# A change to a kernel

A Trainium2 kernel in raw Bass. Each change is traced through the code before it is run; then its result is given, and at the end why.

## The inputs

From the reference program:

~~~python
kernel_name = 'mk_conv_preact_d1_conv_nchw256_r4_664ca6'
_drawn_inputs = setup_inputs
def setup_inputs(seed: int=0):
    np.random.seed(seed)
    _w = jnp.asarray
    def _rec_inputs():
        import jax
        import jax.numpy as jnp
        _gk = jax.random.key(seed)
        x = -0.0003929 + 0.9999 * jax.random.normal(jax.random.fold_in(_gk, 1), (16, 64, 16, 16), jnp.float32)
        return x
    x = _rec_inputs()
    def _L0_conv_setup():
        import jax, jax.numpy as jnp
        import numpy as np
        HEADS = 8
        DIM_HEAD = 16
        DIM = 64
        HIDDEN = HEADS * DIM_HEAD
        EPS = 1e-05
        def group_norm(x, w, b, groups, eps=EPS):
            B, C, H, W = x.shape
            xg = x.reshape(B, groups, C // groups, H, W)
            mu = xg.mean(axis=(2, 3, 4), keepdims=True)
            var = xg.var(axis=(2, 3, 4), keepdims=True)
            xg = (xg - mu) * jax.lax.rsqrt(var + eps)
            x = xg.reshape(B, C, H, W)
            return x * w[None, :, None, None] + b[None, :, None, None]
        key = jax.random.key(seed)
        ks = jax.random.split(key, 4)
        B, H, W = (16, 16, 16)
        x = jax.random.normal(ks[0], (B, DIM, H, W), dtype=jnp.float32)
        qkv_w = jax.random.normal(ks[1], (3 * HIDDEN, DIM), dtype=jnp.float32) * 0.02
        qkv_b = jnp.zeros((3 * HIDDEN,), dtype=jnp.float32)
        out_w = jax.random.normal(ks[2], (DIM, HIDDEN), dtype=jnp.float32) * 0.02
        out_b = jnp.zeros((DIM,), dtype=jnp.float32)
        gn1_w = jnp.ones((DIM,), dtype=jnp.float32)
        gn1_b = jnp.zeros((DIM,), dtype=jnp.float32)
        gn2_w = jnp.ones((DIM,), dtype=jnp.float32)
        gn2_b = jnp.zeros((DIM,), dtype=jnp.float32)
        return {'x': x, 'gn1_w': gn1_w, 'gn1_b': gn1_b, 'qkv_w': qkv_w, 'qkv_b': qkv_b, 'out_w': out_w, 'out_b': out_b, 'gn2_w': gn2_w, 'gn2_b': gn2_b}
    _L0_conv_all = _L0_conv_setup()
    _L0_conv_in = {k: v for k, v in _L0_conv_all.items() if k in ('gn1_w', 'gn1_b', 'qkv_w', 'qkv_b', 'out_w', 'out_b', 'gn2_w', 'gn2_b')}
    del _L0_conv_all
    return {'x': x, 'L0_conv_gn1_w': _L0_conv_in['gn1_w'], 'L0_conv_gn1_b': _L0_conv_in['gn1_b'], 'L0_conv_qkv_w': _L0_conv_in['qkv_w'], 'L0_conv_qkv_b': _L0_conv_in['qkv_b'], 'L0_conv_out_w': _L0_conv_in['out_w'], 'L0_conv_out_b': _L0_conv_in['out_b'], 'L0_conv_gn2_w': _L0_conv_in['gn2_w'], 'L0_conv_gn2_b': _L0_conv_in['gn2_b']}
def setup_inputs(seed=0):
    import zlib
    import numpy as np
    out = dict(_drawn_inputs(seed))
    spreads = {'L0_conv_gn1_w': (1.0, 0.6),
     'L0_conv_gn1_b': (0.0, 0.507),
     'L0_conv_qkv_b': (0.0, 0.1),
     'L0_conv_out_b': (0.0, 0.1),
     'L0_conv_gn2_w': (1.0, 0.2),
     'L0_conv_gn2_b': (0.0, 0.1)}
    factors = {'L0_conv_qkv_w': 3.233}
    for name, (base, spread) in spreads.items():
        noise = np.random.default_rng([zlib.crc32(name.encode()), seed]).standard_normal(out[name].shape)
        drawn = base * np.exp(spread * noise) if base else spread * noise
        out[name] = jnp.asarray(drawn.astype(out[name].dtype))
    for name, factor in factors.items():
        out[name] = (out[name] * factor).astype(out[name].dtype)
    return out
~~~

## The kernel

This version passes the check below.

~~~python
import numpy as np
import concourse.bass as bass
import concourse.mybir as mybir
from contextlib import ExitStack
F32 = mybir.dt.float32
F32R = mybir.dt.float32r
ALU = mybir.AluOpType
ACT = mybir.ActivationFunctionType
AX = mybir.AxisListType
IMAGES, CHANNELS, SIDE = 16, 64, 16
PIX = SIDE * SIDE
HEADS, DIM = 8, 16
HIDDEN = HEADS * DIM
PAIRS = IMAGES // 2
P = 2 * CHANNELS
CHUNKS = PIX // 128
BLOCKS = 2 * CHUNKS
GROUPS = 32
GROUP_CH = CHANNELS // GROUPS
EPS = 1e-5
QSCALE = DIM ** -0.5
FIRST = 2
LOADS = ((0, 2), (2, 5), (5, 8))
DMA = 16
GN1_W, GN1_B, OUT_B, GN2_W, GN2_B, PARAMS = range(6)
CENTER, AVG_IMAGE, HEAD_MASK, MATRICES = range(4)
def attention_kernel(nc, x, params, weights, b_qkv, matrices, out):
    ctx = ExitStack()
    with ctx:
        def sb(name, shape, dt=F32):
            return ctx.enter_context(nc.sbuf_tensor(name, shape, dt))
        def sem(name):
            return ctx.enter_context(nc.semaphore(name))
        x_sb = sb("x_sb", [P, PAIRS, PIX])
        par_avg = sb("par_avg", [P, PARAMS + P])
        par, avg_group = par_avg[:, 0:PARAMS], par_avg[:, PARAMS:PARAMS + P]
        mats = sb("mats", [P, MATRICES, P])
        w_all = sb("w_all", [P, 3 * HIDDEN + CHANNELS])
        w_f, wo_sb = w_all[:, 0:3 * HIDDEN], w_all[:, 3 * HIDDEN:]
        w_hi = sb("w_hi", [P, 3 * HIDDEN], F32R)
        w_lo = sb("w_lo", [P, 3 * HIDDEN], F32R)
        brow = sb("brow", [64, 3 * HIDDEN])
        bsplit = sb("bsplit", [64, 3 * HIDDEN], F32R)
        ones = sb("ones", [64, 512], F32R)
        xstat = sb("xstat", [P, PAIRS, 6])
        xmv = sb("xmv", [P, PAIRS, 2])
        dev = sb("dev", [P, PAIRS])
        dev2 = sb("dev2", [P, PAIRS])
        gvar = sb("gvar", [P, PAIRS])
        pow_in = sb("pow_in", [P, PAIRS, 2])
        rstd = sb("rstd", [P, PAIRS, 2])
        minus_half = sb("minus_half", [P, 2 * PAIRS])
        coef_a = sb("coef_a", [P, PAIRS])
        mean_a = sb("mean_a", [P, PAIRS])
        coef_b = sb("coef_b", [P, PAIRS])
        coef_p = sb("coef_p", [P, PAIRS])
        mean_r = sb("mean_r", [P, PAIRS])
        rest0 = sb("rest0", [P, PAIRS])
        xn = sb("xn", [P, 2, PIX])
        split = sb("split", [P, 2, 2, PIX], F32R)
        xt = sb("xt", [P, 2, 2, PIX], F32R)
        kmx = sb("kmx", [128, BLOCKS * HEADS])
        ek = sb("ek", [128, 2, BLOCKS * HIDDEN])
        tree = sb("tree", [128, BLOCKS * HEADS, 8])
        tree2 = sb("tree2", [128, BLOCKS * HEADS, 4])
        tree3 = sb("tree3", [128, BLOCKS * HEADS, 2])
        ks = sb("ks", [128, 2, BLOCKS * HEADS])
        rks = sb("rks", [128, BLOCKS * HEADS])
        vs = sb("vs", [128, 2, BLOCKS * HIDDEN])
        nqmax = sb("nqmax", [HIDDEN, 2, 2])
        eq = sb("eq", [HIDDEN, 2, 2, PIX])
        qs = sb("qs", [HIDDEN, 2, 2])
        rq = sb("rq", [HIDDEN, 2, 2])
        ctxm = sb("ctxm", [HIDDEN, 2, HIDDEN])
        fold = sb("fold", [HIDDEN, 2, 2, CHANNELS])
        ostat = sb("ostat", [P, 6])
        omv = sb("omv", [P, 2, 2])
        cdev = sb("cdev", [P, 2])
        msq = sb("msq", [P, 2])
        ve = sb("ve", [P, 2])
        orstd = sb("orstd", [P, 2])
        obc = sb("obc", [P, 1])
        tm = sb("tm", [P, 2])
        coef_q = sb("coef_q", [P, 2])
        coef_r = sb("coef_r", [P, 2])
        tt = sb("tt", [P, 2, PIX])
        res = sb("res", [P, 2, PIX])
        def bank(name, shape):
            return ctx.enter_context(nc.psum_tensor(name, shape, F32))
        kv_ps = [bank(f"kv_ps{u}", [128, BLOCKS, 2, HEADS, DIM]) for u in range(2)]
        q_ps = bank("q_ps", [128, 2, PIX])
        c_ps = bank("c_ps", [128, 512])
        o_ps = [bank(f"o_ps{u}", [128, 512]) for u in range(2)]
        MEAN, VAR = PIX, PIX + 1
        ctx_ps = c_ps[:, 0:2 * HIDDEN]
        fold_ps = c_ps[:, 2 * HIDDEN:2 * HIDDEN + 2 * CHANNELS]
        x_in = [sem(f"x_in{n}") for n in range(len(LOADS))]
        par_in, mats_in, w_in, b_in = (sem(n) for n in ("par_in", "mats_in", "w_in", "b_in"))
        b_zero = sem("b_zero")
        ones_ready = sem("ones_ready")
        w_step = sem("w_step")
        w_ready = sem("w_ready")
        b_step = sem("b_step")
        b_ready = sem("b_ready")
        obc_done, obc_ready = sem("obc_done"), sem("obc_ready")
        xstat_ready, xmv_ready, gavg_done = sem("xstat_ready"), sem("xmv_ready"), sem("gavg_done")
        gn_step, pow_ready, rstd_ready = sem("gn_step"), sem("pow_ready"), sem("rstd_ready")
        coef_ready = sem("coef_ready")
        xn_ready, hi_ready, lo_ready = sem("xn_ready"), sem("hi_ready"), sem("lo_ready")
        xt_in = [sem(f"xt_in{u}") for u in range(2)]
        kv_done, q_done = sem("kv_done"), sem("q_done")
        kmax_ready, ksub_ready, kexp_ready = sem("kmax_ready"), sem("ksub_ready"), sem("kexp_ready")
        tree_step = sem("tree_step")
        ksum_ready, rks_ready, vs_ready = sem("ksum_ready"), sem("rks_ready"), sem("vs_ready")
        qmax_ready, qexp_ready, rq_ready = sem("qmax_ready"), sem("qexp_ready"), sem("rq_ready")
        ctx_done, ctxm_ready, fold_done, fold_ready = (
            sem("ctx_done"), sem("ctxm_ready"), sem("fold_done"), sem("fold_ready"))
        out_done, ostat_ready, omv_ready = sem("out_done"), sem("ostat_ready"), sem("omv_ready")
        cen_done, cdev_ready, msq_ready = sem("cen_done"), sem("cdev_ready"), sem("msq_ready")
        var_done, ve_ready, gn2_step, gn2_ready = (
            sem("var_done"), sem("ve_ready"), sem("gn2_step"), sem("gn2_ready"))
        tm_ready = sem("tm_ready")
        tt_ready, res_ready = sem("tt_ready"), sem("res_ready")
        stored = [sem(f"stored{u}") for u in range(2)]
        def at(j, u, lag):
            return 2 * j + u + lag, (u + lag) % 2, j + (u + lag) // 2
        def rows(image):
            return slice(image * CHANNELS, (image + 1) * CHANNELS)
        def there(p):
            return not isinstance(p, int) or 0 <= p < PAIRS
        def wait(eng, semaphore, value):
            if not isinstance(value, int) or value > 0:
                eng.wait_ge(semaphore, value)
        def run_pipeline(eng, step, first, steady, last):
            a, b = steady if LOOPS else (last + 1, last + 1)
            for i in range(first, a):
                step(i // 2, i % 2)
            if b > a:
                with eng.Fori(a // 2, b // 2) as j:
                    for i in (a, a + 1):
                        step(j + (i // 2 - a // 2), i % 2)
            for i in range(b, last + 1):
                step(i // 2, i % 2)
        def of(tensor, p):
            return tensor[:, bass.ds(p, 1)]
        block = ctx.enter_context(nc.Block())
        @block.sync
        def _(sp):
            x_pair = x.rearrange("(p b) c n -> p (b c) n", b=2)
            o_pair = out.rearrange("(p b) c n -> p (b c) n", b=2)
            for n, (a, b) in enumerate(LOADS):
                sp.dma_start(x_sb[:, a:b, :], x_pair[a:b].rearrange("p c n -> c p n")).then_inc(x_in[n], DMA)
            def stack(j, u):
                p, r, h = at(j, u, 2)
                if not there(p):
                    return
                wait(sp, hi_ready, p + 1)
                wait(sp, q_done, p - 1)
                for part in range(2):
                    if part:
                        wait(sp, lo_ready, p + 1)
                    for image in range(2):
                        sp.dma_start(xt[rows(part), r, image, :].bitcast(F32),
                                     split[rows(image), r, part, :].bitcast(F32)).then_inc(xt_in[r], DMA)
            def store(j, u):
                p, r, h = at(j, u, -3)
                if not there(p):
                    return
                wait(sp, res_ready, p + 1)
                sp.dma_start(o_pair[p], res[:, r, :]).then_inc(stored[r], DMA)
            def step(j, u):
                stack(j, u)
                store(j, u)
            run_pipeline(sp, step, -2, (4, 6), PAIRS + 2)
            for u in range(2):
                sp.wait_ge(stored[u], DMA * PAIRS // 2)
        @block.gpsimd
        def _(pool):
            nc.gpsimd.memset(brow[:], 0.0).then_inc(b_zero, 1)
            nc.gpsimd.memset(minus_half[:], -0.5)
            nc.gpsimd.memset(ones[:].bitcast(F32), 1.0).then_inc(ones_ready, 1)
            def group_rstd(g, a, b):
                pool.wait_ge(pow_ready, g + 1)
                nc.gpsimd.tensor_tensor(
                    rstd[:, a:b, :], pow_in[:, a:b, :],
                    minus_half[:, 2 * a:2 * b].rearrange("p (a t) -> p a t", t=2),
                    ALU.pow).then_inc(rstd_ready, 1)
            def low_part(j, u):
                p, r, h = at(j, u, 2)
                if not there(p):
                    return
                wait(pool, hi_ready, p + 1)
                nc.gpsimd.tensor_tensor(split[:, r, 1, :], xn[:, r, :], split[:, r, 0, :].bitcast(F32),
                                        ALU.subtract).then_inc(lo_ready, 1)
            def key_sums(j, u):
                p, r, h = at(j, u, 0)
                if not there(p):
                    return
                wait(pool, kexp_ready, p + 1)
                wait(pool, tree_step, 3 * p)
                e = ek[:, r, :].rearrange("p (g d) -> p g d", d=DIM)
                nc.gpsimd.tensor_tensor(tree[:], e[:, :, 0:8], e[:, :, 8:16], ALU.add).then_inc(tree_step, 1)
                pool.wait_ge(tree_step, 3 * p + 1)
                nc.gpsimd.tensor_tensor(tree2[:], tree[:, :, 0:4], tree[:, :, 4:8],
                                        ALU.add).then_inc(tree_step, 1)
                pool.wait_ge(tree_step, 3 * p + 2)
                wait(pool, ksum_ready, p)
                nc.gpsimd.tensor_tensor(tree3[:], tree2[:, :, 0:2], tree2[:, :, 2:4],
                                        ALU.add).then_inc(tree_step, 1)
                pool.wait_ge(tree_step, 3 * p + 3)
                wait(pool, rks_ready, p - 1)
                nc.gpsimd.tensor_tensor(ks[:, r, :], tree3[:, :, 0], tree3[:, :, 1],
                                        ALU.add).then_inc(ksum_ready, 1)
            def gn2_coefficients(j, u):
                p, r, h = at(j, u, -3)
                if not there(p):
                    return
                wait(pool, ve_ready, p + 1)
                wait(pool, tm_ready, p + 1)
                wait(pool, tt_ready, p - 1)
                nc.gpsimd.tensor_tensor(orstd[:, r:r + 1], ve[:, r:r + 1], minus_half[:, 0:1],
                                        ALU.pow).then_inc(gn2_step, 1)
                pool.wait_ge(gn2_step, 2 * p + 1)
                nc.gpsimd.tensor_tensor(coef_q[:, r:r + 1], orstd[:, r:r + 1], par[:, GN2_W:GN2_W + 1],
                                        ALU.mult).then_inc(gn2_step, 1)
                pool.wait_ge(gn2_step, 2 * p + 2)
                nc.gpsimd.tensor_scalar(coef_r[:, r:r + 1], tm[:, r:r + 1], coef_q[:, r:r + 1],
                                        of(rest0, p), ALU.mult, ALU.add).then_inc(gn2_ready, 1)
            def step(j, u):
                low_part(j, u)
                gn2_coefficients(j, u)
                key_sums(j, u)
            pool.wait_ge(par_in, DMA)
            pool.wait_ge(ones_ready, 1)
            group_rstd(0, 0, FIRST)
            pool.wait_ge(w_step, 2)
            nc.gpsimd.tensor_tensor(w_lo[:], w_f, w_hi[:].bitcast(F32), ALU.subtract).then_inc(w_ready, 1)
            low_part(-1, 0)
            low_part(-1, 1)
            group_rstd(1, FIRST, PAIRS)
            run_pipeline(pool, step, 0, (4, 6), PAIRS + 2)
        @block.scalar
        def _(act):
            act.dma_start(par_avg[:], params).then_inc(par_in, DMA)
            act.dma_start(w_all[:], weights).then_inc(w_in, DMA)
            act.wait_ge(b_zero, 1)
            act.dma_start(brow[0:33:32, :], b_qkv).then_inc(b_in, DMA)
            act.dma_start(mats[:], matrices).then_inc(mats_in, DMA)
            act.preload_act_table(ACT.Exp)
            def split_weights():
                act.wait_ge(w_step, 1)
                nc.scalar.activation(w_hi[:], w_f[:], ACT.Copy).then_inc(w_step, 1)
            def affine(j, u):
                p, r, h = at(j, u, 2)
                if not there(p):
                    return
                wait(act, coef_ready, 1 if isinstance(p, int) and p < FIRST else 2)
                wait(act, lo_ready, p - 1)
                nc.scalar.activation(xn[:, r, :], x_sb[:, p, :], ACT.Identity, bias=of(coef_b, p),
                                     scale=of(coef_a, p)).then_inc(xn_ready, 1)
            def high_part(j, u):
                p, r, h = at(j, u, 2)
                if not there(p):
                    return
                wait(act, xn_ready, p + 1)
                wait(act, xt_in[r], 4 * DMA * h)
                nc.scalar.activation(split[:, r, 0, :], xn[:, r, :], ACT.Copy).then_inc(hi_ready, 1)
            def key_exp(j, u):
                p, r, h = at(j, u, 0)
                if not there(p):
                    return
                wait(act, ksub_ready, p + 1)
                nc.scalar.activation(ek[:, r, :], ek[:, r, :], ACT.Exp).then_inc(kexp_ready, 1)
            def query_exp(j, u):
                p, r, h = at(j, u, 0)
                if not there(p):
                    return
                wait(act, qmax_ready, p + 1)
                wait(act, out_done, p - 1)
                wait(act, rq_ready, p - 1)
                for image in range(2):
                    last = nc.scalar.activation(eq[:, r, image, :], q_ps[:, image, :], ACT.Exp,
                                                bias=nqmax[:, r, image:image + 1],
                                                accum_out=qs[:, r, image:image + 1])
                last.then_inc(qexp_ready, 1)
            def fold_copy(j, u):
                p, r, h = at(j, u, -1)
                if not there(p):
                    return
                wait(act, fold_done, p + 1)
                wait(act, rq_ready, p + 1)
                wait(act, out_done, p - 1)
                for image in range(2):
                    last = nc.scalar.activation(fold[:, r, image, :],
                                                fold_ps[:, image * CHANNELS:(image + 1) * CHANNELS],
                                                ACT.Copy, scale=rq[:, r, image:image + 1])
                last.then_inc(fold_ready, 1)
            def normalise(j, u):
                p, r, h = at(j, u, -3)
                if not there(p):
                    return
                wait(act, gn2_ready, p + 1)
                wait(act, res_ready, p - 1)
                nc.scalar.activation(tt[:, r, :], o_ps[r][:, 0:PIX], ACT.Identity,
                                     bias=coef_r[:, r:r + 1], scale=coef_q[:, r:r + 1]).then_inc(tt_ready, 1)
            def step(j, u):
                affine(j, u)
                high_part(j, u)
                key_exp(j, u)
                normalise(j, u)
                query_exp(j, u)
                fold_copy(j, u)
            split_weights()
            affine(-1, 0)
            high_part(-1, 0)
            affine(-1, 1)
            high_part(-1, 1)
            key_exp(0, 0)
            query_exp(0, 0)
            affine(0, 0)
            high_part(0, 0)
            run_pipeline(act, step, 1, (4, 6), PAIRS + 2)
        @block.tensor
        def _(pe):
            def group_average(g, a, b):
                pe.wait_ge(xmv_ready, g + 1)
                nc.tensor.matmul(o_ps[g][:, 0:2 * (b - a)], avg_group,
                                 xmv[:, a:b, :], start=True, stop=True).then_inc(gavg_done, 1)
            def keys_values(j, u):
                p, r, h = at(j, u, 1)
                if not there(p):
                    return
                wait(pe, xt_in[r], 4 * DMA * (h + 1))
                wait(pe, vs_ready, p - 1)
                for image in range(2):
                    for chunk in range(CHUNKS):
                        nc.tensor.matmul(kv_ps[r][:, image * CHUNKS + chunk, :, :, :], ones[:, 0:128],
                                         bsplit[:, HIDDEN:3 * HIDDEN], start=(chunk == 0), stop=False,
                                         skip_group_check=True)
                    for chunk in range(CHUNKS):
                        pixels = xt[:, r, image, chunk * 128:(chunk + 1) * 128]
                        for w in (w_hi, w_lo):
                            ins = nc.tensor.matmul(kv_ps[r][:, image * CHUNKS + chunk, :, :, :], pixels,
                                                   w[:, HIDDEN:3 * HIDDEN], start=False,
                                                   stop=(chunk == CHUNKS - 1 and w is w_lo),
                                                   skip_group_check=True)
                ins.then_inc(kv_done, 1)
            def queries(j, u):
                p, r, h = at(j, u, 1)
                if not there(p):
                    return
                wait(pe, xt_in[r], 4 * DMA * (h + 1))
                wait(pe, qexp_ready, p)
                nc.tensor.matmul(q_ps[:, :, :], bsplit[:, 0:HIDDEN],
                                 ones[:].rearrange("p (i n) -> p i n", i=2), start=True, stop=False,
                                 skip_group_check=True)
                for w in (w_hi, w_lo):
                    ins = nc.tensor.matmul(q_ps[:, :, :], w[:, 0:HIDDEN], xt[:, r, :, :], start=False,
                                           stop=(w is w_lo), skip_group_check=True)
                ins.then_inc(q_done, 1)
            def context(j, u):
                p, r, h = at(j, u, -1)
                if not there(p):
                    return
                wait(pe, vs_ready, p + 1)
                wait(pe, fold_ready, p)
                for blk in range(BLOCKS):
                    image, chunk = divmod(blk, CHUNKS)
                    cols = slice(blk * HIDDEN, (blk + 1) * HIDDEN)
                    ins = nc.tensor.matmul(ctx_ps[:, image * HIDDEN:(image + 1) * HIDDEN],
                                           vs[:, r, cols], ek[:, r, cols],
                                           start=(blk == 0), stop=(chunk == CHUNKS - 1), skip_group_check=True)
                ins.then_inc(ctx_done, 1)
            def folds(j, u):
                p, r, h = at(j, u, -1)
                if not there(p):
                    return
                wait(pe, ctxm_ready, p + 1)
                for image in range(2):
                    ins = nc.tensor.matmul(fold_ps[:, image * CHANNELS:(image + 1) * CHANNELS],
                                           ctxm[:, image, :], wo_sb[:], start=False, stop=True,
                                           skip_group_check=True)
                ins.then_inc(fold_done, 1)
            def outputs(j, u):
                p, r, h = at(j, u, -2)
                if not there(p):
                    return
                wait(pe, fold_ready, p + 1)
                wait(pe, tt_ready, p - 1)
                for image in range(2):
                    ins = nc.tensor.matmul(o_ps[r][image * CHANNELS:(image + 1) * CHANNELS, 0:PIX],
                                           fold[:, r, image, :], eq[:, r, image, :], start=True, stop=True)
                ins.then_inc(out_done, 1)
            def centre(j, u):
                p, r, h = at(j, u, -2)
                if not there(p):
                    return
                wait(pe, omv_ready, p + 1)
                nc.tensor.matmul(o_ps[r][:, MEAN:MEAN + 1], mats[:, CENTER, :], omv[:, r, 0:1],
                                 start=True, stop=True).then_inc(cen_done, 1)
            def variance(j, u):
                p, r, h = at(j, u, -3)
                if not there(p):
                    return
                wait(pe, msq_ready, p + 1)
                nc.tensor.matmul(o_ps[r][:, VAR:VAR + 1], mats[:, AVG_IMAGE, :], msq[:, r:r + 1],
                                 start=True, stop=True).then_inc(var_done, 1)
            def step(j, u):
                outputs(j, u)
                variance(j, u)
                context(j, u)
                keys_values(j, u)
                folds(j, u)
                centre(j, u)
                queries(j, u)
            pe.wait_ge(par_in, DMA)
            group_average(0, 0, FIRST)
            group_average(1, FIRST, PAIRS)
            pe.wait_ge(mats_in, DMA)
            nc.tensor.matmul(c_ps[:, 0:1], mats[:, CENTER, :], par[:, OUT_B:OUT_B + 1],
                             start=True, stop=True).then_inc(obc_done, 1)
            pe.wait_ge(ones_ready, 1)
            pe.wait_ge(b_ready, 1)
            pe.wait_ge(w_ready, 1)
            keys_values(-1, 1)
            queries(-1, 1)
            keys_values(0, 0)
            queries(0, 0)
            pe.wait_ge(obc_ready, 1)
            run_pipeline(pe, step, 1, (3, 7), PAIRS + 2)
        @block.vector
        def _(dve):
            def channel_stats(g, a, b):
                for n, (first, last) in enumerate(LOADS):
                    for p in range(max(a, first), min(b, last)):
                        dve.wait_ge(x_in[n], DMA)
                        nc.vector.bn_stats(xstat[:, p, :], x_sb[:, p, :]).then_inc(xstat_ready, 1)
                for p in range(a, b):
                    dve.wait_ge(xstat_ready, p + 1)
                    ins = nc.vector.bn_aggr(xmv[:, p, :], xstat[:, p, :])
                ins.then_inc(xmv_ready, 1)
            def group_variance(g, a, b):
                n = b - a
                avg = o_ps[g][:, 0:2 * n].rearrange("p (a t) -> p a t", t=2)
                s = GN_STEPS * g
                dve.wait_ge(gavg_done, g + 1)
                nc.vector.tensor_tensor(dev[:, a:b], xmv[:, a:b, 0], avg[:, :, 0],
                                        ALU.subtract).then_inc(gn_step, 1)
                dve.wait_ge(gn_step, s + 1)
                nc.vector.tensor_tensor(dev2[:, a:b], dev[:, a:b], dev[:, a:b], ALU.mult).then_inc(gn_step, 1)
                dve.wait_ge(gn_step, s + 2)
                nc.vector.tensor_tensor(gvar[:, a:b], dev2[:, a:b], avg[:, :, 1], ALU.add).then_inc(gn_step, 1)
                dve.wait_ge(gn_step, s + 3)
                nc.vector.tensor_scalar(pow_in[:, a:b, 0], gvar[:, a:b], EPS, None, ALU.add)
                nc.vector.tensor_scalar(pow_in[:, a:b, 1], gvar[:, a:b], 1.0 + EPS, EPS * EPS,
                                        ALU.mult, ALU.add).then_inc(pow_ready, 1)
            def group_coefficients(g, a, b):
                n = b - a
                avg = o_ps[g][:, 0:2 * n].rearrange("p (a t) -> p a t", t=2)
                s = GN_STEPS * g
                dve.wait_ge(rstd_ready, g + 1)
                dve.wait_ge(par_in, DMA)
                nc.vector.tensor_scalar(coef_a[:, a:b], rstd[:, a:b, 1], par[:, GN1_W:GN1_W + 1], None,
                                        ALU.mult).then_inc(gn_step, 1)
                nc.vector.tensor_scalar(coef_p[:, a:b], rstd[:, a:b, 0], 1.0, None, ALU.add)
                nc.vector.tensor_tensor(mean_r[:, a:b], rstd[:, a:b, 0], avg[:, :, 0],
                                        ALU.mult).then_inc(gn_step, 1)
                dve.wait_ge(gn_step, s + 5)
                nc.vector.tensor_tensor(mean_a[:, a:b], coef_a[:, a:b], avg[:, :, 0],
                                        ALU.mult).then_inc(gn_step, 1)
                nc.vector.tensor_scalar(rest0[:, a:b], mean_r[:, a:b], -1.0, par[:, GN2_B:GN2_B + 1],
                                        ALU.mult, ALU.add)
                dve.wait_ge(gn_step, s + 6)
                nc.vector.tensor_scalar(coef_b[:, a:b], mean_a[:, a:b], -1.0, par[:, GN1_B:GN1_B + 1],
                                        ALU.mult, ALU.add).then_inc(coef_ready, 1)
            def prepare_weights():
                dve.wait_ge(w_in, DMA)
                nc.vector.tensor_scalar(w_f[:, 0:HIDDEN], w_f[:, 0:HIDDEN], QSCALE, None,
                                        ALU.mult).then_inc(w_step, 1)
            def prepare_bias():
                dve.wait_ge(b_in, DMA)
                nc.vector.tensor_scalar(brow[:, 0:HIDDEN], brow[:, 0:HIDDEN], QSCALE, None,
                                        ALU.mult).then_inc(b_step, 1)
                dve.wait_ge(b_step, 1)
                nc.vector.tensor_copy(bsplit[:], brow[:]).then_inc(b_step, 1)
                dve.wait_ge(b_step, 2)
                nc.vector.tensor_tensor(bsplit[32:33, :], brow[32:33, :], bsplit[32:33, :].bitcast(F32),
                                        ALU.subtract).then_inc(b_ready, 1)
            def keys_of(r):
                return kv_ps[r][:, :, 0, :, :]
            def values_of(r):
                return kv_ps[r][:, :, 1, :, :]
            def per_head(t):
                return t.rearrange("p (b g d) -> p b g d", b=BLOCKS, g=HEADS)
            def spread(t):
                return t.rearrange("p (b g) -> p b g", b=BLOCKS).unsqueeze(3).broadcast_to(
                    [128, BLOCKS, HEADS, DIM])
            def key_max(j, u):
                p, r, h = at(j, u, 0)
                if not there(p):
                    return
                wait(dve, kv_done, p + 1)
                wait(dve, ksub_ready, p)
                nc.vector.tensor_reduce(kmx[:], keys_of(r), AX.X, ALU.max).then_inc(kmax_ready, 1)
            def key_shift(j, u):
                p, r, h = at(j, u, 0)
                if not there(p):
                    return
                wait(dve, kmax_ready, p + 1)
                wait(dve, ctx_done, p - 1)
                nc.vector.tensor_tensor(per_head(ek[:, r, :]), keys_of(r), spread(kmx[:]),
                                        ALU.subtract).then_inc(ksub_ready, 1)
            def query_max(j, u):
                p, r, h = at(j, u, 0)
                if not there(p):
                    return
                wait(dve, q_done, p + 1)
                nc.vector.tensor_reduce(nqmax[:, r, :], q_ps[:, :, :], AX.X, ALU.max,
                                        negate=True).then_inc(qmax_ready, 1)
            def key_norm(j, u):
                p, r, h = at(j, u, -1)
                if not there(p):
                    return
                wait(dve, ksum_ready, p + 1)
                wait(dve, vs_ready, p)
                nc.vector.reciprocal(rks[:], ks[:, r, :]).then_inc(rks_ready, 1)
            def scale_values(j, u):
                p, r, h = at(j, u, -1)
                if not there(p):
                    return
                wait(dve, rks_ready, p + 1)
                wait(dve, ctx_done, p - 1)
                nc.vector.tensor_tensor(per_head(vs[:, r, :]), values_of(r), spread(rks[:]),
                                        ALU.mult).then_inc(vs_ready, 1)
            def mask_context(j, u):
                p, r, h = at(j, u, -1)
                if not there(p):
                    return
                wait(dve, qexp_ready, p + 1)
                wait(dve, fold_ready, p - 1)
                nc.vector.reciprocal(rq[:, r, :], qs[:, r, :]).then_inc(rq_ready, 1)
                wait(dve, ctx_done, p + 1)
                wait(dve, fold_done, p)
                nc.vector.tensor_tensor(ctxm[:], ctx_ps.rearrange("p (i d) -> p i d", i=2),
                                        mats[:, HEAD_MASK, :].unsqueeze(1).broadcast_to([P, 2, HIDDEN]),
                                        ALU.mult).then_inc(ctxm_ready, 1)
            def output_stats(j, u):
                p, r, h = at(j, u, -2)
                if not there(p):
                    return
                wait(dve, out_done, p + 1)
                wait(dve, omv_ready, p)
                nc.vector.bn_stats(ostat[:], o_ps[r][:, 0:PIX]).then_inc(ostat_ready, 1)
            def output_moments_waits(j, u):
                p, r, h = at(j, u, -2)
                if not there(p):
                    return
                wait(dve, ostat_ready, p + 1)
                wait(dve, tm_ready, p - 1)
            def output_moments(j, u):
                p, r, h = at(j, u, -2)
                if not there(p):
                    return
                nc.vector.bn_aggr(omv[:, r, :], ostat[:]).then_inc(omv_ready, 1)
            def deviation(j, u):
                p, r, h = at(j, u, -3)
                if not there(p):
                    return
                wait(dve, obc_ready, 1)
                wait(dve, cen_done, p + 1)
                nc.vector.tensor_tensor(cdev[:, r:r + 1], o_ps[r][:, MEAN:MEAN + 1], obc[:],
                                        ALU.add).then_inc(cdev_ready, 1)
            def squared_deviation(j, u):
                p, r, h = at(j, u, -3)
                if not there(p):
                    return
                wait(dve, cdev_ready, p + 1)
                nc.vector.scalar_tensor_tensor(out=msq[:, r:r + 1], in0=cdev[:, r:r + 1],
                                               scalar=cdev[:, r:r + 1], in1=omv[:, r, 1:2],
                                               op0=ALU.mult, op1=ALU.add).then_inc(msq_ready, 1)
                nc.vector.tensor_tensor(tm[:, r:r + 1], cdev[:, r:r + 1], omv[:, r, 0:1],
                                        ALU.subtract).then_inc(tm_ready, 1)
            def variance_eps(j, u):
                p, r, h = at(j, u, -3)
                if not there(p):
                    return
                wait(dve, var_done, p + 1)
                nc.vector.tensor_scalar(ve[:, r:r + 1], o_ps[r][:, VAR:VAR + 1], EPS, None, ALU.add).then_inc(ve_ready, 1)
            def finish(j, u):
                p, r, h = at(j, u, -3)
                if not there(p):
                    return
                wait(dve, tt_ready, p + 1)
                wait(dve, stored[r], DMA * h)
                nc.vector.scalar_tensor_tensor(out=res[:, r, :], in0=x_sb[:, p, :], scalar=of(coef_p, p),
                                               in1=tt[:, r, :], op0=ALU.mult,
                                               op1=ALU.add).then_inc(res_ready, 1)
            def step(j, u):
                key_max(j, u)
                deviation(j, u)
                key_norm(j, u)
                squared_deviation(j, u)
                scale_values(j, u)
                variance_eps(j, u)
                key_shift(j, u)
                query_max(j, u)
                mask_context(j, u)
                output_stats(j, u)
                output_moments_waits(j, u)
                finish(j, u)
                output_moments(j, u)
            channel_stats(0, 0, FIRST)
            group_variance(0, 0, FIRST)
            prepare_weights()
            prepare_bias()
            group_coefficients(0, 0, FIRST)
            channel_stats(1, FIRST, PAIRS)
            group_variance(1, FIRST, PAIRS)
            dve.wait_ge(obc_done, 1)
            nc.vector.tensor_copy(obc[:], c_ps[:, 0:1]).then_inc(obc_ready, 1)
            step(0, 0)
            group_coefficients(1, FIRST, PAIRS)
            run_pipeline(dve, step, 1, (4, 8), PAIRS + 2)
GN_STEPS = 6
LOOPS = True
def kernel(**inputs):
    import concourse.bacc as bacc
    from concourse.bass_utils import run_bass_kernel_spmd
    arr = {k: np.ascontiguousarray(v) for k, v in inputs.items()}
    names = ("gn1_w", "gn1_b", "out_b", "gn2_w", "gn2_b")
    params = np.stack([np.concatenate([arr["L0_conv_" + n]] * 2) for n in names], axis=1)
    c = np.arange(P)
    group = (c[:, None] // GROUP_CH == c[None, :] // GROUP_CH) / GROUP_CH
    image = (c[:, None] // CHANNELS == c[None, :] // CHANNELS) / CHANNELS
    heads = c[:, None] // DIM == c[None, :] // DIM
    matrices = np.stack([np.eye(P) - image, image, heads], axis=1).astype(np.float32)
    data = {
        "x": arr["x"].reshape(IMAGES, CHANNELS, PIX),
        "params": np.concatenate([params, group.astype(np.float32)], axis=1),
        "weights": np.concatenate([np.concatenate([arr["L0_conv_qkv_w"].T] * 2), arr["L0_conv_out_w"].T], axis=1),
        "b_qkv": np.stack([arr["L0_conv_qkv_b"]] * 2),
        "matrices": matrices,
    }
    nc = bacc.Bacc("TRN2", target_bir_lowering=False, num_devices=1)
    args = [nc.dram_tensor(n + "_dram", a.shape, mybir.dt.from_np(a.dtype), kind="ExternalInput").ap()
            for n, a in data.items()]
    out = nc.dram_tensor("out_dram", (IMAGES, CHANNELS, PIX), F32, kind="ExternalOutput").ap()
    attention_kernel(nc, *args, out)
    r = run_bass_kernel_spmd(nc, [{n + "_dram": a for n, a in data.items()}], core_ids=[0])
    return r.results[0]["out_dram"].reshape(IMAGES, CHANNELS, SIDE, SIDE)
~~~

## The check

Each version is built for the chip and then run in the instruction-level simulator with its race detector on. The run must end, and the outputs must be finite and agree with the reference within bounds. A version can fail by a data race, a semaphore race, a deadlock, NaN or inf, wrong values, a read of memory that it has not written, or a refusal by the build. The simulator fills memory that was never written with NaN and refuses most reads of bytes that still belong to an earlier tile.

## Change 1, to the kernel above

~~~diff
--- before.py
+++ after.py
@@ -19,8 +19,8 @@
 GROUP_CH = CHANNELS // GROUPS
 EPS = 1e-5
 QSCALE = DIM ** -0.5
-FIRST = 2
-LOADS = ((0, 2), (2, 5), (5, 8))
+NORMED = ((0, 1), (1, 3), (3, 8))
+LOADS = ((0, 1), (1, 3), (3, 8))
 DMA = 16
 GN1_W, GN1_B, OUT_B, GN2_W, GN2_B, PARAMS = range(6)
 CENTER, AVG_IMAGE, HEAD_MASK, MATRICES = range(4)
@@ -94,6 +94,7 @@
         MEAN, VAR = PIX, PIX + 1
         ctx_ps = c_ps[:, 0:2 * HIDDEN]
         fold_ps = c_ps[:, 2 * HIDDEN:2 * HIDDEN + 2 * CHANNELS]
+        gavg_banks = (o_ps[0], o_ps[1], c_ps)
         x_in = [sem(f"x_in{n}") for n in range(len(LOADS))]
         par_in, mats_in, w_in, b_in = (sem(n) for n in ("par_in", "mats_in", "w_in", "b_in"))
         b_zero = sem("b_zero")
@@ -108,7 +109,7 @@
         coef_ready = sem("coef_ready")
         xn_ready, hi_ready, lo_ready = sem("xn_ready"), sem("hi_ready"), sem("lo_ready")
         xt_in = [sem(f"xt_in{u}") for u in range(2)]
-        kv_done, q_done = sem("kv_done"), sem("q_done")
+        image1_done, kv_done, q_done = sem("image1_done"), sem("kv_done"), sem("q_done")
         kmax_ready, ksub_ready, kexp_ready = sem("kmax_ready"), sem("ksub_ready"), sem("kexp_ready")
         tree_step = sem("tree_step")
         ksum_ready, rks_ready, vs_ready = sem("ksum_ready"), sem("rks_ready"), sem("vs_ready")
@@ -128,6 +129,10 @@
             return slice(image * CHANNELS, (image + 1) * CHANNELS)
         def there(p):
             return not isinstance(p, int) or 0 <= p < PAIRS
+        def stacked(p):
+            return not isinstance(p, int) or 1 <= p < PAIRS
+        def stacks(r, h):
+            return h + r - 1
         def wait(eng, semaphore, value):
             if not isinstance(value, int) or value > 0:
                 eng.wait_ge(semaphore, value)
@@ -141,6 +146,8 @@
                         step(j + (i // 2 - a // 2), i % 2)
             for i in range(b, last + 1):
                 step(i // 2, i % 2)
+        def group_of(p):
+            return next(g for g, (a, b) in enumerate(NORMED) if p < b) if isinstance(p, int) else len(NORMED) - 1
         def of(tensor, p):
             return tensor[:, bass.ds(p, 1)]
         block = ctx.enter_context(nc.Block())
@@ -152,13 +159,13 @@
                 sp.dma_start(x_sb[:, a:b, :], x_pair[a:b].rearrange("p c n -> c p n")).then_inc(x_in[n], DMA)
             def stack(j, u):
                 p, r, h = at(j, u, 2)
-                if not there(p):
-                    return
-                wait(sp, hi_ready, p + 1)
+                if not stacked(p):
+                    return
+                wait(sp, hi_ready, p)
                 wait(sp, q_done, p - 1)
                 for part in range(2):
                     if part:
-                        wait(sp, lo_ready, p + 1)
+                        wait(sp, lo_ready, p)
                     for image in range(2):
                         sp.dma_start(xt[rows(part), r, image, :].bitcast(F32),
                                      split[rows(image), r, part, :].bitcast(F32)).then_inc(xt_in[r], DMA)
@@ -171,7 +178,7 @@
             def step(j, u):
                 stack(j, u)
                 store(j, u)
-            run_pipeline(sp, step, -2, (4, 6), PAIRS + 2)
+            run_pipeline(sp, step, -1, (4, 6), PAIRS + 2)
             for u in range(2):
                 sp.wait_ge(stored[u], DMA * PAIRS // 2)
         @block.gpsimd
@@ -179,7 +186,8 @@
             nc.gpsimd.memset(brow[:], 0.0).then_inc(b_zero, 1)
             nc.gpsimd.memset(minus_half[:], -0.5)
             nc.gpsimd.memset(ones[:].bitcast(F32), 1.0).then_inc(ones_ready, 1)
-            def group_rstd(g, a, b):
+            def group_rstd(g):
+                a, b = NORMED[g]
                 pool.wait_ge(pow_ready, g + 1)
                 nc.gpsimd.tensor_tensor(
                     rstd[:, a:b, :], pow_in[:, a:b, :],
@@ -187,9 +195,9 @@
                     ALU.pow).then_inc(rstd_ready, 1)
             def low_part(j, u):
                 p, r, h = at(j, u, 2)
-                if not there(p):
-                    return
-                wait(pool, hi_ready, p + 1)
+                if not stacked(p):
+                    return
+                wait(pool, hi_ready, p)
                 nc.gpsimd.tensor_tensor(split[:, r, 1, :], xn[:, r, :], split[:, r, 0, :].bitcast(F32),
                                         ALU.subtract).then_inc(lo_ready, 1)
             def key_sums(j, u):
@@ -232,12 +240,12 @@
                 key_sums(j, u)
             pool.wait_ge(par_in, DMA)
             pool.wait_ge(ones_ready, 1)
-            group_rstd(0, 0, FIRST)
+            group_rstd(0)
+            group_rstd(1)
             pool.wait_ge(w_step, 2)
             nc.gpsimd.tensor_tensor(w_lo[:], w_f, w_hi[:].bitcast(F32), ALU.subtract).then_inc(w_ready, 1)
-            low_part(-1, 0)
             low_part(-1, 1)
-            group_rstd(1, FIRST, PAIRS)
+            group_rstd(2)
             run_pipeline(pool, step, 0, (4, 6), PAIRS + 2)
         @block.scalar
         def _(act):
@@ -251,19 +259,21 @@
                 act.wait_ge(w_step, 1)
                 nc.scalar.activation(w_hi[:], w_f[:], ACT.Copy).then_inc(w_step, 1)
             def affine(j, u):
-                p, r, h = at(j, u, 2)
-                if not there(p):
-                    return
-                wait(act, coef_ready, 1 if isinstance(p, int) and p < FIRST else 2)
-                wait(act, lo_ready, p - 1)
+                p, r, h = at(j, u, 3)
+                if not there(p):
+                    return
+                wait(act, coef_ready, group_of(p) + 1)
+                wait(act, lo_ready, p - 2)
+                if isinstance(p, int) and p == 2:
+                    wait(act, q_done, 1)
                 nc.scalar.activation(xn[:, r, :], x_sb[:, p, :], ACT.Identity, bias=of(coef_b, p),
                                      scale=of(coef_a, p)).then_inc(xn_ready, 1)
             def high_part(j, u):
-                p, r, h = at(j, u, 2)
-                if not there(p):
+                p, r, h = at(j, u, 3)
+                if not stacked(p):
                     return
                 wait(act, xn_ready, p + 1)
-                wait(act, xt_in[r], 4 * DMA * h)
+                wait(act, xt_in[r], 4 * DMA * stacks(r, h))
                 nc.scalar.activation(split[:, r, 0, :], xn[:, r, :], ACT.Copy).then_inc(hi_ready, 1)
             def key_exp(j, u):
                 p, r, h = at(j, u, 0)
@@ -310,27 +320,33 @@
                 normalise(j, u)
                 query_exp(j, u)
                 fold_copy(j, u)
+            affine(-2, 1)
             split_weights()
             affine(-1, 0)
             high_part(-1, 0)
+            key_exp(0, 0)
+            query_exp(0, 0)
             affine(-1, 1)
             high_part(-1, 1)
-            key_exp(0, 0)
-            query_exp(0, 0)
             affine(0, 0)
             high_part(0, 0)
             run_pipeline(act, step, 1, (4, 6), PAIRS + 2)
         @block.tensor
         def _(pe):
-            def group_average(g, a, b):
+            def warm_up(count):
+                for n in range(count):
+                    nc.tensor.matmul(kv_ps[1][:, 0:2, :, :, :], ones[:, 0:128], ones[:], start=True,
+                                     stop=True)
+            def group_average(g):
+                a, b = NORMED[g]
                 pe.wait_ge(xmv_ready, g + 1)
-                nc.tensor.matmul(o_ps[g][:, 0:2 * (b - a)], avg_group,
+                nc.tensor.matmul(gavg_banks[g][:, 0:2 * (b - a)], avg_group,
                                  xmv[:, a:b, :], start=True, stop=True).then_inc(gavg_done, 1)
             def keys_values(j, u):
                 p, r, h = at(j, u, 1)
-                if not there(p):
-                    return
-                wait(pe, xt_in[r], 4 * DMA * (h + 1))
+                if not stacked(p):
+                    return
+                wait(pe, xt_in[r], 4 * DMA * (stacks(r, h) + 1))
                 wait(pe, vs_ready, p - 1)
                 for image in range(2):
                     for chunk in range(CHUNKS):
@@ -347,9 +363,9 @@
                 ins.then_inc(kv_done, 1)
             def queries(j, u):
                 p, r, h = at(j, u, 1)
-                if not there(p):
-                    return
-                wait(pe, xt_in[r], 4 * DMA * (h + 1))
+                if not stacked(p):
+                    return
+                wait(pe, xt_in[r], 4 * DMA * (stacks(r, h) + 1))
                 wait(pe, qexp_ready, p)
                 nc.tensor.matmul(q_ps[:, :, :], bsplit[:, 0:HIDDEN],
                                  ones[:].rearrange("p (i n) -> p i n", i=2), start=True, stop=False,
@@ -413,24 +429,53 @@
                 folds(j, u)
                 centre(j, u)
                 queries(j, u)
+            def first_products():
+                pe.wait_ge(xn_ready, 1)
+                pe.wait_ge(w_step, 1)
+                for image in (1, 0):
+                    for chunk in range(CHUNKS):
+                        nc.tensor.matmul(kv_ps[0][:, image * CHUNKS + chunk, :, :, :],
+                                         xn[rows(image), 0, chunk * 128:(chunk + 1) * 128],
+                                         w_f[rows(image), HIDDEN:3 * HIDDEN], start=(chunk == 0), stop=False,
+                                         skip_group_check=True)
+                    if image == 1:
+                        nc.tensor.matmul(q_ps[:, 1, :], w_f[rows(1), 0:HIDDEN], xn[rows(1), 0, :],
+                                         start=True, stop=False, skip_group_check=True).then_inc(image1_done, 1)
+                pe.wait_ge(b_ready, 1)
+                for blk in range(BLOCKS):
+                    if blk == CHUNKS:
+                        pe.wait_ge(image1_done, 1)
+                    ins = nc.tensor.matmul(kv_ps[0][:, blk, :, :, :], ones[:, 0:128],
+                                           bsplit[:, HIDDEN:3 * HIDDEN], start=False,
+                                           stop=(blk % CHUNKS == CHUNKS - 1), skip_group_check=True)
+                ins.then_inc(kv_done, 1)
+                nc.tensor.matmul(q_ps[:, 0, :], w_f[rows(0), 0:HIDDEN], xn[rows(0), 0, :],
+                                 start=False, stop=False, skip_group_check=True)
+                nc.tensor.matmul(q_ps[:, :, :], bsplit[:, 0:HIDDEN],
+                                 ones[:].rearrange("p (i n) -> p i n", i=2), start=False, stop=True,
+                                 skip_group_check=True).then_inc(q_done, 1)
+            pe.wait_ge(ones_ready, 1)
+            warm_up(WARM[0])
             pe.wait_ge(par_in, DMA)
-            group_average(0, 0, FIRST)
-            group_average(1, FIRST, PAIRS)
+            group_average(0)
+            group_average(1)
+            warm_up(WARM[1])
+            first_products()
+            group_average(2)
             pe.wait_ge(mats_in, DMA)
-            nc.tensor.matmul(c_ps[:, 0:1], mats[:, CENTER, :], par[:, OUT_B:OUT_B + 1],
+            pe.wait_ge(coef_ready, 1)
+            nc.tensor.matmul(o_ps[0][:, 0:1], mats[:, CENTER, :], par[:, OUT_B:OUT_B + 1],
                              start=True, stop=True).then_inc(obc_done, 1)
-            pe.wait_ge(ones_ready, 1)
-            pe.wait_ge(b_ready, 1)
             pe.wait_ge(w_ready, 1)
-            keys_values(-1, 1)
-            queries(-1, 1)
             keys_values(0, 0)
             queries(0, 0)
+            pe.wait_ge(coef_ready, len(NORMED))
             pe.wait_ge(obc_ready, 1)
             run_pipeline(pe, step, 1, (3, 7), PAIRS + 2)
         @block.vector
         def _(dve):
-            def channel_stats(g, a, b):
+            def channel_stats(g):
+                a, b = NORMED[g]
                 for n, (first, last) in enumerate(LOADS):
                     for p in range(max(a, first), min(b, last)):
                         dve.wait_ge(x_in[n], DMA)
@@ -439,9 +484,9 @@
                     dve.wait_ge(xstat_ready, p + 1)
                     ins = nc.vector.bn_aggr(xmv[:, p, :], xstat[:, p, :])
                 ins.then_inc(xmv_ready, 1)
-            def group_variance(g, a, b):
-                n = b - a
-                avg = o_ps[g][:, 0:2 * n].rearrange("p (a t) -> p a t", t=2)
+            def group_variance(g):
+                a, b = NORMED[g]
+                avg = gavg_banks[g][:, 0:2 * (b - a)].rearrange("p (a t) -> p a t", t=2)
                 s = GN_STEPS * g
                 dve.wait_ge(gavg_done, g + 1)
                 nc.vector.tensor_tensor(dev[:, a:b], xmv[:, a:b, 0], avg[:, :, 0],
@@ -454,9 +499,9 @@
                 nc.vector.tensor_scalar(pow_in[:, a:b, 0], gvar[:, a:b], EPS, None, ALU.add)
                 nc.vector.tensor_scalar(pow_in[:, a:b, 1], gvar[:, a:b], 1.0 + EPS, EPS * EPS,
                                         ALU.mult, ALU.add).then_inc(pow_ready, 1)
-            def group_coefficients(g, a, b):
-                n = b - a
-                avg = o_ps[g][:, 0:2 * n].rearrange("p (a t) -> p a t", t=2)
+            def group_coefficients(g):
+                a, b = NORMED[g]
+                avg = gavg_banks[g][:, 0:2 * (b - a)].rearrange("p (a t) -> p a t", t=2)
                 s = GN_STEPS * g
                 dve.wait_ge(rstd_ready, g + 1)
                 dve.wait_ge(par_in, DMA)
@@ -609,20 +654,24 @@
                 output_moments_waits(j, u)
                 finish(j, u)
                 output_moments(j, u)
-            channel_stats(0, 0, FIRST)
-            group_variance(0, 0, FIRST)
+            channel_stats(0)
+            group_variance(0)
             prepare_weights()
+            channel_stats(1)
+            group_coefficients(0)
+            group_variance(1)
             prepare_bias()
-            group_coefficients(0, 0, FIRST)
-            channel_stats(1, FIRST, PAIRS)
-            group_variance(1, FIRST, PAIRS)
+            channel_stats(2)
+            group_coefficients(1)
+            group_variance(2)
+            step(0, 0)
             dve.wait_ge(obc_done, 1)
-            nc.vector.tensor_copy(obc[:], c_ps[:, 0:1]).then_inc(obc_ready, 1)
-            step(0, 0)
-            group_coefficients(1, FIRST, PAIRS)
+            nc.vector.tensor_copy(obc[:], o_ps[0][:, 0:1]).then_inc(obc_ready, 1)
+            group_coefficients(2)
             run_pipeline(dve, step, 1, (4, 8), PAIRS + 2)
 GN_STEPS = 6
 LOOPS = True
+WARM = (0, 0)
 def kernel(**inputs):
     import concourse.bacc as bacc
     from concourse.bass_utils import run_bass_kernel_spmd
~~~

### Trace

1. The hunks in order.
- Constants: `FIRST` becomes `NORMED`, and `LOADS` becomes (0,1),(1,3),(3,8).
- `gavg_banks` puts the three group averages in `o_ps[0]`, `o_ps[1]` and `c_ps`.
- `image1_done` is a new semaphore.
- `stacked`, `stacks` and `group_of` are new helpers.
- Sync: `stack` skips pair 0, lowers its `hi_ready`/`lo_ready` targets to p, and starts at -1.
- Pool: `group_rstd` takes three groups and `low_part` skips pair 0.
- Scalar: `affine` and `high_part` move from lag 2 to lag 3, and the prologue is reordered.
- Tensor: `warm_up` (zero trips), `first_products` and a changed prologue. `keys_values`/`queries` skip pair 0.
- Vector: three groups, interleaved. `obc` is now read from `o_ps[0]`.

2. `gn_step` targets with `GN_STEPS = 6`. Program order on the vector queue is variance 0 (1 to 3), coefficients 0 (4 to 6), variance 1 (7 to 9), coefficients 1 (10 to 12), variance 2 (13 to 15), coefficients 2 (16 to 18). Each wait `s + k` with s = 0, 6, 12 names the right increment.

3. Does the prologue deadlock? Vector `channel_stats(1)` precedes `group_coefficients(0)`, which needs only `rstd_ready` 1 from Pool's first call. `group_variance(1)` needs `gavg_done` 2, and the tensor queue issues both averages before `first_products`. `first_products` needs `xn_ready` 1 (`affine(-2, 1)`: p = -4+1+3 = 0, r = 0), `w_step` 1 and `b_ready`; all three come before vector's wait for `gavg_done` 3. `group_rstd(2)` sits behind `low_part(-1, 1)` (p = 1), which needs `high_part(-1, 0)`, and scalar issues that before `key_exp(0, 0)`. Behind `first_products` and `group_average(2)`, `obc_done` needs only `mats_in` and `coef_ready` 1. No cycle appears.

4. Is `first_products` sound in PSUM? `kv_ps[0]` is 4·2·128 fp32, 4 KiB, so image 0 occupies one bank and image 1 the next. `start=(chunk == 0)` clears each bank once, and chunk 1 then overwrites its clear columns. `q_ps` is one bank: image 1 opens it with `start=True`, image 0 follows with `start=False` onto clear bits, and the bias accumulates on both. The Trainium skill's page on PSUM warns that different row tiles may not write one bank at the same time. Image 1 uses partitions 64 to 127. The bias and image 0 use 0 to 63, and the bias reaches image 1's bank only behind `pe.wait_ge(image1_done, 1)`; the image 0 query product follows it too. The increment is on the last image 1 matmul, and that skill has matmuls completing in program order. Operands agree: K is 64 on both sides, and `weights` holds the transposed qkv matrix twice.

5. Reuse of banks after the averages. `c_ps` holds group 2 until `group_coefficients(2)`; the first `context` (p = 0, i = 1) follows `pe.wait_ge(coef_ready, len(NORMED))`. The `obc` product enters `o_ps[0]` after `coef_ready` 1, when group 0's reads are over, and `outputs` for pair 0 follows `obc_ready`. Closed.

6. Rings of `xn`, `split` and `xt`. Pair 2 reuses `xn` slot 0, which the tensor engine read for pair 0; `wait(act, q_done, 1)` covers it. Pair 3 waits `lo_ready` 1 (pair 1's low part). `stacks`: pair 1 (r 1, h 0) gives 0, pair 2 (r 0, h 1) gives 0, pair 3 gives 1, pair 4 (r 0, h 2) gives 1, so the `xt_in` targets of 64 per stack agree with earlier use. `stack` for pair 3 waits `q_done` 2, which is pair 1's queries. These hold.

7. Does lag 3 fit scalar's steady range? The call is unchanged: `run_pipeline(act, step, 1, (4, 6), PAIRS + 2)`. Prologue: `affine(0, 0)` is p = 3. i = 1, 2, 3 give p = 4, 5, 6. The loop is `eng.Fori(2, 3)`, one trip with j = 2. i = 4 is `step(j, 0)`: p = 2·2+0+3 = 7, the last pair. i = 5 is `step(j, 1)`: p = 4+1+3 = 8, while `PAIRS` is 8 and legal indices end at 7.

8. Does a guard drop p = 8? `there` returns `not isinstance(p, int) or 0 <= p < PAIRS`, and `stacked` has the same form. Inside the loop p is built from the loop variable; if that is not a Python int, both return True. At lag 2 the same loop reached 6 and 7, which needed no guard. The other engines that use lag 2 in (4, 6), Sync and Pool, still stop at 7. The tensor loop runs i = 3 to 6 at lag 1, and so also ends at 7. Only scalar runs over.

9. What p = 8 touches. `x_sb[:, p, :]` addresses elements 2048 to 2303 of a row that has 2048. `of(coef_b, p)` and `of(coef_a, p)` address column 8 of tensors `[P, PAIRS]`. The skill's SBUF page says that an access running past its row continues in the same partition, into whatever is allocated after it. So the instruction leaves three tensors at once.

10. Could it be harmless? The waits are satisfiable: `coef_ready` 3, `lo_ready` 6, `xt_in[0]` 64·stacks(0, 4) = 192, reached by pairs 2, 4 and 6. The result goes to `xn` slot 0 and `split` slot 0, whose pair 6 readers are already covered. The extra `hi_ready` raises the count to 8, and no later waiter uses the excess. So neither a hang nor a wrong output follows; the fault is the access itself. It is seen either when the access pattern's range is checked at build or when the address is resolved in the run. The code of those checks is not printed, so whether `bass.ds` rejects a range that ends at 9 is not shown.

11. Weighing. The ordering, counts, banks and prologue hold. One fault is certain on every schedule: scalar's looped `affine` addresses pair 8 of 8. The forecast is an access out of bounds. A smaller chance lies with a build refusal under another letter, and a smaller one with a pass if nothing checks the dynamic index, because the surplus result is unused.

Verdict before the run: it reads memory that it has not written, or goes out of bounds (chance of passing: 12 in 100).

### Result

The version passed the check.

## Why change 1 passed

A near version failed with a data race:

~~~text
PsumBankConflict: PSUM bank conflict (core 0): PE WRITE(kv_ps0) and the earlier PE WRITE(kv_ps0) both use PSUM bank 1, partitions 0-31, and nothing orders them: the earlier instruction is PE instruction #6 and engine PE is only synchronized with PE instructions through #2. PSUM collision: two Tensor Engine matmuls from different row tiles (stationary operands at SBUF partitions 64 and 0, tiling mode 64x128) write the same PSUM bank quadrant (partitions 0-127 and 0-127) without ordering. The PE array runs different row tiles of one tiling mode concurrently; on trn2 this is NRT error 1004 (PSUM_COLLISION) at 4 or more fp32 columns per matmul and silently wrong sums at 1-2 columns.
[cut]
~~~

From that version to this one:

~~~diff
--- before.py
+++ after.py
@@ -110,5 +110,5 @@
         xn_ready, hi_ready, lo_ready = sem("xn_ready"), sem("hi_ready"), sem("lo_ready")
         xt_in = [sem(f"xt_in{u}") for u in range(2)]
-        kv_done, q_done = sem("kv_done"), sem("q_done")
+        image1_done, kv_done, q_done = sem("image1_done"), sem("kv_done"), sem("q_done")
         kmax_ready, ksub_ready, kexp_ready = sem("kmax_ready"), sem("ksub_ready"), sem("kexp_ready")
         tree_step = sem("tree_step")
@@ -433,5 +433,5 @@
                 pe.wait_ge(xn_ready, 1)
                 pe.wait_ge(w_step, 1)
-                for image in range(2):
+                for image in (1, 0):
                     for chunk in range(CHUNKS):
                         nc.tensor.matmul(kv_ps[0][:, image * CHUNKS + chunk, :, :, :],
@@ -439,13 +439,17 @@
                                          w_f[rows(image), HIDDEN:3 * HIDDEN], start=(chunk == 0), stop=False,
                                          skip_group_check=True)
+                    if image == 1:
+                        nc.tensor.matmul(q_ps[:, 1, :], w_f[rows(1), 0:HIDDEN], xn[rows(1), 0, :],
+                                         start=True, stop=False, skip_group_check=True).then_inc(image1_done, 1)
                 pe.wait_ge(b_ready, 1)
                 for blk in range(BLOCKS):
+                    if blk == CHUNKS:
+                        pe.wait_ge(image1_done, 1)
                     ins = nc.tensor.matmul(kv_ps[0][:, blk, :, :, :], ones[:, 0:128],
                                            bsplit[:, HIDDEN:3 * HIDDEN], start=False,
                                            stop=(blk % CHUNKS == CHUNKS - 1), skip_group_check=True)
                 ins.then_inc(kv_done, 1)
-                for image in range(2):
-                    nc.tensor.matmul(q_ps[:, image, :], w_f[rows(image), 0:HIDDEN], xn[rows(image), 0, :],
-                                     start=(image == 0), stop=False, skip_group_check=True)
+                nc.tensor.matmul(q_ps[:, 0, :], w_f[rows(0), 0:HIDDEN], xn[rows(0), 0, :],
+                                 start=False, stop=False, skip_group_check=True)
                 nc.tensor.matmul(q_ps[:, :, :], bsplit[:, 0:HIDDEN],
                                  ones[:].rearrange("p (i n) -> p i n", i=2), start=False, stop=True,
~~~

The likeliest place to break was `first_products`, where matmuls on two row tiles write the same PSUM banks. The deciding rule is stated in the message and on the skill page on PSUM: matmuls from different row tiles of one tiling mode must not write one bank quadrant unordered.

Image 1's products have their stationary operand at partition 64. The bias matmuls, `ones[:, 0:128]` over 64 rows, start at 0. `kv_ps[0]` fills two banks, so both kinds meet in image 1's bank.

The near version issued image 0, image 1, then all bias blocks; the only wait between products and bias was `pe.wait_ge(b_ready, 1)`, which counts a vector increment and orders none of these products. Its message names partitions 64 and 0 on `kv_ps0`, bank 1; in `kv_ps[0]` only image 1's bank takes writes from both, so the pair is an image 1 product and a bias matmul.

This version issues `for image in (1, 0)`, puts `image1_done` on image 1's last matmul, and runs `pe.wait_ge(image1_done, 1)` at `blk == CHUNKS`. Between them only bank 0 is written, all from partition 0. The skill's TensorE page has matmuls complete in program order, so that increment covers image 1's earlier products. The later `q_ps[:, 0, :]` and bias writes also follow the wait; whether the near version's `q_ps` writes also collided is not shown.

On a chip. No chip run of this version is shown, and a pass in the simulator leaves that open.

The trace in hindsight. Step 4 closed the real risk correctly. Steps 8 to 11 went wrong over pair 8, which step 11 called a fault "certain on every schedule". Step 7's arithmetic is right whether or not `j` in `with eng.Fori(a // 2, b // 2) as j:` is symbolic: 2·2+1+3 is 8. Two things were assumed: that the one-trip `Fori(2, 3)` gives a non-integer `j`, and that the check objects if pair 8 is addressed.

The pass refutes at least one of them but does not say which. An integer `j` would let `there` and `stacked` drop the pair. Otherwise the surplus work reads past its rows unflagged and is never consumed. Neither alternative was run apart, and whether the passing version still carries that access is unsettled.

Step 8 held the warning itself: the guard turns on `isinstance(p, int)`. Step 10 had already found satisfied waits and an unused result. Printed code therefore supported a doubt, with no wrong values, and not a certainty.

To carry over. When a change splits one matmul group over stationary operands at different start partitions, check every pair that writes one PSUM bank for a wait between the row tiles. An overrun that hangs on whether a loop variable is a Python int is a possibility to weigh, not a certain fault.
